# A change to a kernel

A Trainium2 kernel in raw Bass for eight cores. Each change is traced through the code before it is run; then its result is given, and at the end why.

## The inputs

From the reference program:

~~~python
kernel_name = 'mk_vit_tower_cls_d2_tok_img512_r4_559c61'
~~~

The reference program's inputs, by name, type and shape, before any split over the cores:

~~~text
x: float32 [8, 32, 32, 29]
cls_tok: float32 [1, 1, 128]
L0_tok_W: float32 [29, 128]
L0_attn_Wq: float32 [128, 512]
L0_attn_Wk: float32 [128, 512]
L0_attn_Wv: float32 [128, 1024]
L0_attn_Wo: float32 [1024, 128]
L0_attn_bo: float32 [128]
L0_attn_gamma: float32 [128]
L0_attn_beta: float32 [128]
L0_ffn_W_q: float32 [128, 1024]
L0_ffn_keys: float32 [8, 64, 2, 64]
L0_ffn_down_embed: float32 [16384, 128]
L0_ffn_up_embed: float32 [16384, 128]
L1_attn_kernel: float32 [3, 128, 128]
L1_ffn_r_w1: float32 [128, 32]
L1_ffn_r_b1: float32 [32]
L1_ffn_r_w2: float32 [32, 3]
L1_ffn_r_b2: float32 [3]
L1_ffn_wq0: float32 [128, 128]
L1_ffn_wk0: float32 [128, 128]
L1_ffn_wv0: float32 [128, 128]
L1_ffn_wo0: float32 [128, 128]
L1_ffn_wq1: float32 [128, 128]
L1_ffn_wk1: float32 [128, 64]
L1_ffn_wv1: float32 [128, 64]
L1_ffn_wo1: float32 [128, 128]
L1_ffn_wq2: float32 [128, 128]
L1_ffn_wk2: float32 [128, 16]
L1_ffn_wv2: float32 [128, 16]
L1_ffn_wo2: float32 [128, 128]
~~~

## The kernel

This version passes the check below. Parts that the changes do not touch are left out, as marked.

~~~python
import math
from contextlib import ExitStack
import numpy as np
import concourse.bass as bass
from concourse import mybir
FP32 = mybir.dt.float32
I32 = mybir.dt.int32
FR = mybir.dt.float32r
ALU = mybir.AluOpType
ACT = mybir.ActivationFunctionType
AX = mybir.AxisListType.X
CORES = 8
IMAGES = 2
SEQ = 1025
F = 29
D = 128
H0, K0 = 8, 64
# ... lines 18 to 21 left out
T = 114
NT = 9
SP = T * NT
CH = 342
NC = SP // CH
LAST = SEQ - (NT - 1) * T
BANK = 512
RUN = [TOPK // (i + 1) for i in range(TOPK)]
START = [sum(RUN[:i]) for i in range(TOPK)]
NCAND = sum(RUN)
SINGLES = next(i for i in range(TOPK) if RUN[i] == 1)
REMOVED = -3.0e38
UNITS = H0 * NT
CHUNKS = H0 * NC
STREAM = IMAGES * UNITS
ALL_CHUNKS = IMAGES * CHUNKS
# ... lines 38 to 41 left out
PHASE = 3 * H0
PAIRS = STREAM // 6
# ... lines 44 to 50 left out
PEER_VALUES = 59
HIDDEN_STEP = 3
# ... lines 53 to 58 stand in the diff
OWN_ADDS = (131, 133, 134)
OWN_RSTD = 135
# ... lines 61 to 63 left out
GROUPS = IMAGES * NC
GROUPS_IN = 4
LOOKS_IN = 3 * GROUPS_IN
TILES = IMAGES * NT
POST_STEPS = 31
def block_of(cc):
# ... lines 70 to 75 stand in the diff
    return look_slot(lt // 3) + 8 * (lt % 3)
def post_steps(slot, place):
    found = []
    for g in range(GROUPS - 1):
        k = 3 * (slot - post_slot(g)) + place
# ... lines 81 to 84 left out
SCALED = 12
# ... lines 86 to 183 left out
def vit_kernel(nc, x, cls_tok, W, Wq, Wk, Wv, Wo, bo, gamma, beta, W_q, keys, down, up, qkv,
               r_w1, r_b1, r_w2, r_b2, wq, wk, wv, wo, pe, out):
    ctx = ExitStack()
    with ctx:
        def sb(name, shape, dt=FP32):
            return ctx.enter_context(nc.sbuf_tensor(name, shape, dt))
        def signal(name):
            return ctx.enter_context(nc.semaphore(name))
        ps = ctx.enter_context(nc.psum_tensor("ps", [128, 8 * BANK], FP32))
        def banks(first, n, p, w):
            return ps[0:p, first * BANK:(first + n) * BANK].rearrange("p (n w) -> p n w", n=n)[:, :, 0:w]
        ident = sb("ident", [128, 128])
# ... lines 196 to 200 left out
        ones1 = sb("ones1", [1, 128])
# ... lines 202 to 208 left out
        w_vo = sb("w_vo", [D, H0, D])
# ... lines 210 to 230 left out
        xnT_look = chosen[:, 0:SP]
# ... lines 232 to 237 left out
        xnT = sb("xnT", [D, SP])
# ... lines 239 to 241 left out
        rst = sb("rst", [T, 4, NT])
        mv_h = sb("mv_h", [T, NT, 2])
# ... lines 244 to 252 stand in the diff
        own_rst = spare[:, 6 * NT:10 * NT].rearrange("p (i t) -> p i t", i=4)
        small = sb("small", [128, 64])
        token_sums = sb("token_sums", [128, 2, 3])
        rowmax = sb("rowmax", [T, UNITS])
        rowsum = sb("rowsum", [T, UNITS])
# ... lines 258 to 264 stand in the diff
            words = (math.prod(shape[1:]) + 7) // 8 * 8
            assert word + words <= arena_words
# ... lines 267 to 278 stand in the diff
        k1T = big[:, SP:2 * SP]
        w_qT = big[:, 0:D]
        v1 = big[0:T, 2 * SP:2 * SP + NT * D].rearrange("p (t n) -> p t n", t=NT)
        o = 2 * SP + NT * D
        pt1 = big[0:T, o:o + 2 * SP].rearrange("p (r k q) -> p r k q", r=2, k=NT)
        o = NT * 256
        o2T = big[:, o:o + 2 * SP].rearrange("p (g s) -> p g s", g=2)
        o += 2 * SP
        p2 = big[0:T, o:o + 8 * CH].rearrange("p (r j q) -> p r j q", r=4, j=2)
        o = max(o + 8 * CH, 2 * SP + NT * D + 4 * SP)
        q_even, o = place("q_even", o, [T, 4, SP], FR)
        q_odd = nc.alloc_sbuf_tensor_at("q_odd", [T, 4, SP], FR, offset=nc.lookup_mloc(rings).addr)
        q_head = (q_even, q_odd)
        head_rows = (slice(0, 64), slice(64, T))
        k4, o = place("k4", o, [128, 4, SP], FR)
# ... lines 294 to 300 stand in the diff
        cand = stage[0:T, 0:2 * NE_HEADS * NCAND].rearrange("p (r h c) -> p r h c", r=2, h=NE_HEADS)
        left = stage[0:T, 2 * NE_HEADS * NCAND:4 * NE_HEADS * NCAND].rearrange("p (r h c) -> p r h c", r=2, h=NE_HEADS)
# ... lines 303 to 305 left out
        wexp = sb("wexp", [T, IMAGES, NT, NCAND])
        hexp = sb("hexp", [T, IMAGES, NT, NCAND])
        wexpT = stage[0:NCAND, 0:SP]
# ... lines 309 to 315 left out
        pool_setup = signal("pool_setup")
# ... lines 317 to 332 left out
        high_done = signal("high_done")
# ... lines 334 to 342 left out
        probT_sb = signal("probT_sb")
        pv_done = signal("pv_done")
        oT_ready = signal("oT_ready")
        oproj_done = signal("oproj_done")
        y_added = signal("y_added")
        over_sums_ready = signal("over_sums_ready")
# ... lines 349 to 369 left out
        own_wexpT_ps = signal("own_wexpT_ps")
# ... lines 371 to 376 stand in the diff
        ksum_ready = signal("ksum_ready")
# ... lines 378 to 419 left out
        tokens_sb = signal("tokens_sb")
# ... lines 421 to 426 left out
        def _(sp):
# ... lines 428 to 430 left out
            def load_image(b):
# ... lines 432 to 435 left out
                sp.dma_start(xin[0:LAST, NT - 1, :], xb[T * (NT - 1) - 1:SEQ - 1, :]).then_inc(x_loaded, 16)
# ... lines 437 to 440 left out
            def load(dst, src):
                NLOAD[0] += 16
                sp.dma_start(dst, src).then_inc(loaded, 16)
# ... lines 444 to 447 left out
            def load_late(dst, src):
                NLATE[0] += 16
                sp.dma_start(dst, src).then_inc(late_loaded, 16)
# ... lines 451 to 468 left out
            def move(i, dst, src, from_rows):
                n = pairs_before(i) % STAGED
                sp.dma_start(dst.bitcast(FP32), src[from_rows, n, :].bitcast(FP32)).then_inc(moved[n], 16)
            def move_keys(i, pair, c):
                if pair >= 4:
                    sp.wait_ge(score_ps, 2 * PHASE + 6 * (pair - 4) + 6)
# ... lines 475 to 492 left out
            def load_routes():
                sp.wait_ge(routes_free, 1)
                for i, nkv in enumerate(KV_OPTS):
                    sp.dma_start(w_all[:, i, 0:D], wq[i]).then_inc(routes_loaded, 16)
                    for hh in range(H1):
# ... lines 498 to 501 left out
                        sp.dma_start(wo_all[32 * (hh % 4):32 * (hh % 4) + K1, i, hh // 4, :],
                                     wo[i][hh * K1:(hh + 1) * K1, :]).then_inc(routes_loaded, 16)
            def finish():
# ... lines 505 to 509 left out
                sp.dma_start(out[T * (NT - 1):SEQ, :], y[0:LAST, NT - 1, :]).then_inc(stored, 16)
# ... lines 511 to 515 left out
        def _(pool):
            nc.gpsimd.memset(xin[:], 0.0).then_inc(xin_zero, 1)
# ... lines 518 to 525 stand in the diff
            nc.gpsimd.affine_select(out=sum_row[:].rearrange("p (j c) -> p j c", c=32),
                                    in_=sum_row[:].rearrange("p (j c) -> p j c", c=32),
# ... lines 528 to 533 left out
            nc.gpsimd.iota(rank_i[:], pattern=[[-T, NT]], base=RANK0,
                           channel_multiplier=-1).then_inc(pool_setup, 1)
            done = [0]
            def link(ins):
                done[0] += 1
                ins.then_inc(pool_seq, 1)
                pool.wait_ge(pool_seq, done[0])
            def candidates(n, parts=(0, 1)):
# ... lines 542 to 551 left out
                if 1 in parts:
                    w = TOPK - SINGLES
                    nc.gpsimd.tensor_tensor(sums[:, :, START[SINGLES]:NCAND], sx[:, :, SINGLES:TOPK],
                                            sy[:, :, 0:1].broadcast_to([T, NE_HEADS, w]),
                                            ALU.add).then_inc(cand_ready, 1)
# ... lines 557 to 559 left out
            def weigh(n):
# ... lines 561 to 564 left out
                nc.gpsimd.tensor_tensor(w, w, marks_, ALU.mult).then_inc(weighed, 1)
            def normalise_weights(n):
                pool.wait_ge(wsum_ready, n + 1)
                w = prob_of(n)
                over = look_over[:, n % 2, :].rearrange("p (g a) -> p g a", a=1)
                nc.gpsimd.tensor_tensor(w, w, over.broadcast_to([T, NE_HEADS, NCAND]),
                                        ALU.mult).then_inc(wnorm_ready, 1)
            def add_values(cc):
                image, c, _ = block_of(cc)
                sum_ = (xn if image else y)[:, 3 * c:3 * c + 3, :]
                pool.wait_ge(y_added, SCALED)
                pool.wait_ge(values_copied, cc - SCALED + 1)
                nc.gpsimd.tensor_tensor(sum_, sum_, value_sb, ALU.add).then_inc(values_added, 1)
            def stream():
                for s in range(STREAM + LAST_SLOTS + 8):
                    cc = s // 3 - 3
# ... lines 581 to 609 left out
            pool.wait_ge(pv_done, ALL_CHUNKS)
            nc.gpsimd.memset(p1ring[:, :, SEQ:SP], 0.0).then_inc(p1_pads, 1)
# ... lines 612 to 620 left out
        def _(act):
            def copy(dst, src):
                return nc.scalar.activation(dst, src, ACT.Copy)
            def normed_T(k, dst, first):
                act.wait_ge(xnT_ps[k], 1)
                copy(dst[:].rearrange("p (c w) -> p c w", c=NC), banks(first, 3, D, CH)).then_inc(xnT_ready[k], 1)
            def summed_T(k, n):
# ... lines 628 to 633 left out
                copy(xnT[:, SEQ:SP], ps[:, (NC - 1) * BANK + SEQ - last_:(NC - 1) * BANK + CH]).then_inc(xnT_ready[k], 1)
            def patches(n):
                act.wait_ge(xT_ps, n)
                copy(xinT.rearrange("p (c w) -> p c w", c=NC), banks(0, 3, F, CH)).then_inc(xT_ready, 1)
            def sims_out(n):
# ... lines 639 to 641 left out
                copy(sims[:, n % 2, :], ps[0:T, 7 * BANK:8 * BANK]).then_inc(sim_sb, 1)
            def look_exp(n):
                act.wait_ge(logit_ready, n + 1)
                nc.scalar.activation(prob_of(n), prob_of(n), ACT.Exp).then_inc(cexp_done, 1)
            def look_hidden(g):
                act.wait_ge(hexp_ps, g + 1)
                tiles = hexp[:, g // NC, 3 * (g % NC):3 * (g % NC) + 3, :]
                copy(tiles.rearrange("p t c -> p (t c)"),
                     ps[0:T, 7 * BANK:7 * BANK + 3 * NCAND]).then_inc(hidden_sb, 1)
            def look_tokens(g):
                act.wait_ge(tokens_ps, NC + g + 1)
                c = g % NC
                copy(xnT_look[:, CH * c:CH * (c + 1)], ps[:, 7 * BANK:7 * BANK + CH]).then_inc(tokens_sb, 1)
# ... lines 655 to 657 left out
            def weights_T(n):
                act.wait_ge(wexpT_ps, n)
                copy(wexpT.rearrange("p (c w) -> p c w", c=NC), banks(3, 3, NCAND, CH)).then_inc(wexpT_sb, 1)
# ... lines 661 to 667 stand in the diff
                    for j in range(3):
                        last = nc.scalar.activation(value_sb[:, j, :], ps[0:T, 7 * BANK + j * D:7 * BANK + (j + 1) * D],
                                                    ACT.Copy, scale=rrec[:, at + j:at + j + 1])
                    last.then_inc(values_copied, 1)
                def high_part(i):
                    _, _, kind, n, c = JOBS[i]
                    if kind == "o":
                        if c >= SCALED:
                            values_out(c)
                        return
                    if kind == "m":
                        act.wait_ge(fuse_ps, c + 1)
                        dst = (w_vT[:], w_vo[:])[c // 2][:, 4 * (c % 2):4 * (c % 2) + 4, :]
                        bank = ps[:, job_bank(i) * BANK:(job_bank(i) + 1) * BANK]
                        copy(dst.rearrange("p h n -> p (h n)"), bank).then_inc(fuse_sb, 1)
# ... lines 683 to 685 left out
                    if kind == "t":
                        act.wait_ge(tokens_ps, c + 1)
                        copy(xnT_peer[:, CH * c:CH * (c + 1)], ps[:, 7 * BANK:7 * BANK + CH]).then_inc(tokens_sb, 1)
# ... lines 689 to 700 left out
                    if kind == "y":
                        act.wait_ge(xnT_ps[2], c + 1)
                        copy(xnT[:, CH * c:CH * (c + 1)], ps[:, 7 * BANK:7 * BANK + CH]).then_inc(xnT_ready[2], 1)
                        return
                    if kind == "w":
                        act.wait_ge(setup_ps, c + 1)
                        half = 4 * 2 * DKEY
                        dst = (look_qT[:, 0:half], look_qT[:, half:2 * half], look_keysT, w_down[:],
                               w_sim[:, 0:BANK], w_sim[:, BANK:2 * BANK])[c]
                        copy(dst, ps[:, 7 * BANK:7 * BANK + dst.shape[1]]).then_inc(setup_sb, 1)
                        return
                    act.wait_ge(job_ps, projections_before(i) + 1)
                    bank = ps[:, job_bank(i) * BANK:(job_bank(i) + 1) * BANK]
# ... lines 714 to 721 stand in the diff
                            earlier = next(k for k in range(i) if is_pair(JOBS[k]) and pairs_before(k) == staged - STAGED)
                            act.wait_ge(moved[staged % STAGED], moved_through(earlier))
                        copy(pair_high[:, staged % STAGED, :], bank[:, 0:CH]).then_inc(high_done, 1)
                for i in jobs_at(-1, 0):
                    high_part(i)
                for s in range(STREAM + LAST_SLOTS):
                    if s < STREAM:
# ... lines 729 to 731 left out
                        copy(ring[:, s % 2, :].rearrange("p (c w) -> p c w", c=NC),
                             banks(0, 3, T, CH)).then_inc(score_sb, 1)
                    for i in jobs_at(s, 0):
                        high_part(i)
# ... lines 736 to 742 stand in the diff
                    if (s - 8) % 3 == 0 and 0 <= c < ALL_CHUNKS:
                        act.wait_ge(pv_done, c + 1)
                        if c >= 2:
                            act.wait_ge(oproj_done, c - 1)
                        copy(oT[:, c % 2, :], ps[:, 6 * BANK:6 * BANK + CH]).then_inc(oT_ready, 1)
# ... lines 748 to 750 left out
                    if 0 <= u < STREAM:
                        c, j = u // 3, u % 3
# ... lines 753 to 763 stand in the diff
                        gelu(0)
            def second_projections():
                act.wait_ge(q1_ps, 1)
                nc.scalar.activation(q1T.rearrange("p (c w) -> p c w", c=NC), banks(0, 3, D, CH),
                                     ACT.Copy, scale=0.125).then_inc(q1_act, 1)
                act.wait_ge(q1_ps, 2)
                copy(k1T.rearrange("p (c w) -> p c w", c=NC), banks(3, 3, D, CH)).then_inc(k1_ready, 1)
                act.wait_ge(q1_ps, 3)
                copy(v1.rearrange("p (c j) d -> p c (j d)", c=NC), banks(0, 3, T, 3 * D)).then_inc(q1_act, 1)
            def look_and_attend():
                left = TILES - LOOKS_IN
                for s in range(NT + 1):
                    u = s - 1
                    if 0 <= u:
# ... lines 778 to 780 left out
                        copy(pt1[:, u % 2, :, :].rearrange("p (i k) q -> p i (k q)", i=NC),
                             banks(3, 3, T, CH)).then_inc(p1T_sb, 1)
                    if s < NT:
# ... lines 784 to 786 left out
                        nc.scalar.activation(p1ring[:, s % 2, 0:SEQ], ps[0:T, 0:SEQ], ACT.Exp,
                                             bias=rowmax[:, s:s + 1], scale=1.0,
                                             accum_out=rowsum[:, s:s + 1]).then_inc(p1_ready, 1)
# ... lines 790 to 799 left out
            def routed_setup():
# ... lines 801 to 804 left out
                for i, (kind, g, c) in enumerate(BUILDS):
# ... lines 806 to 808 left out
                    dst = qk_high[:, "qk".index(kind), CH * c:CH * (c + 1)]
                    src = ps[:, i % BUILD_BANKS * BANK:i % BUILD_BANKS * BANK + CH]
                    if kind == "q":
                        copy(dst, src).then_inc(build_high, 1)
# ... lines 813 to 815 left out
            def result_chunk(gc):
                g, c = gc // NC, gc % NC
                act.wait_ge(pv3_quad, (gc + 1) * NT)
                copy(o2T[:, g, CH * c:CH * (c + 1)], ps[:, 6 * BANK:6 * BANK + CH]).then_inc(o3_sb, 1)
            def routed_attention():
                for m in range(QUADS + 1):
                    if m < QUADS:
                        kk = LAST if m % NT == NT - 1 else T
                        for n in (2 * m, 2 * m + 1):
# ... lines 825 to 827 left out
                            nc.scalar.activation(p2[0:kk, n % 4, :, :], banks(pair_banks("score", n, 0), 2, kk, CH),
                                                 ACT.Exp).then_inc(p3_ready, 1)
                    if m > 0 and m % NT == 0:
                        result_chunk(m // NT - 1)
            def load(dst, src):
                NLOAD[0] += 16
                act.dma_start(dst, src).then_inc(loaded, 16)
# ... lines 835 to 846 left out
            copy(w_qT, ps[:, 7 * BANK:7 * BANK + D]).then_inc(q1_act, 1)
# ... lines 848 to 852 left out
        def _(dve):
            dve.wait_ge(pool_setup, 2)
# ... lines 855 to 862 left out
            def link(ins):
                done[0] += 1
                ins.then_inc(dve_seq, 1)
                dve.wait_ge(dve_seq, done[0])
# ... lines 867 to 941 left out
            def own_step(s, place):
                if s == OWN_WEIGHTS and place == 0:
                    expert_weights(1)
                elif s in OWN_ADDS and place == 0:
                    c = OWN_ADDS.index(s)
                    tiles = h[:, 3 * c:3 * c + 3, :].rearrange("p t d -> p (t d)")
                    dve.wait_ge(own_eout_ps, c + 1)
                    nc.vector.tensor_tensor(tiles, ps[0:T, 7 * BANK:7 * BANK + 3 * D], tiles,
                                            ALU.add).then_inc(own_added, 1)
# ... lines 951 to 959 left out
                elif s in OWN_NORM and place == 0:
                    c = OWN_NORM.index(s)
                    dve.wait_ge(dve_seq, own_done[0])
                    for t in range(3 * c, 3 * c + 3):
                        last = nc.vector.tensor_scalar(y[:, t, :], h[:, t, :], mv_h[:, t, 0:1], rst_h[:, 0, t:t + 1],
                                                       ALU.subtract, ALU.mult)
                    last.then_inc(xn_ready[2], 1)
            own_done = [0]
            def post_step(g, k):
                sum_, res = ((y, h), (xn, h_new))[g // NC]
                first, end = 3 * (g % NC), 3 * (g % NC) + 3
                def of(v):
                    return v[:, first:end, :]
                def thrice(v):
                    return v[:].rearrange("p (a n) -> p a n", a=1).broadcast_to([T, 3, D])
                if k == 0:
                    through = CHUNKS * (g // NC) + H0 * (g % NC + 1)
                    if through <= SCALED:
# ... lines 978 to 983 stand in the diff
                    for t in range(first, end):
                        last = nc.vector.bn_stats(stats[:, t, :], (sum_ if k == 0 else res)[:, t, :])
                elif k <= 12:
                    last = rstd_step(k - 1, POST_EPS, first, end)
                elif k == 13:
                    last = normalise(sum_, sum_, first, end)
                elif k == 14:
                    dve.wait_ge(late_loaded, NLATE[0])
                    last = nc.vector.tensor_tensor(of(sum_), of(sum_), thrice(gamma_t), ALU.mult)
                elif k == 15:
                    last = nc.vector.tensor_tensor(of(sum_), of(sum_), thrice(beta_t), ALU.add)
# ... lines 995 to 998 left out
                else:
                    normalise(sum_, res, first, end).then_inc(look_ready, 1)
                    return
                post_done[g] = counted(last)
            post_done = [0] * GROUPS
            def stream():
                dve.wait_ge(loaded, NLOAD[0])
                nc.vector.tensor_tensor(y[:], xn[:], over_tiles(bo_t), ALU.add)
                def rest(i):
                    n = pairs_before(i) % STAGED
                    dve.wait_ge(high_done, projections_before(i) + 1)
                    nc.vector.tensor_tensor(pair_rest[:, n, :], ps[:, job_bank(i) * BANK:job_bank(i) * BANK + CH],
                                            pair_high[:, n, :].bitcast(FP32), ALU.subtract).then_inc(rest_done, 1)
                for i in jobs_at(-1, 0):
                    if is_pair(JOBS[i]):
# ... lines 1014 to 1023 stand in the diff
                        post_step(g, k)
# ... lines 1025 to 1027 left out
                        if is_pair(JOBS[i]):
                            rest(i)
# ... lines 1030 to 1036 stand in the diff
                            last = nc.vector.scalar_tensor_tensor(
                                y[:, 3 * c + j, :], ps[0:T, 7 * BANK + j * D:7 * BANK + (j + 1) * D],
                                rrec[:, at + j:at + j + 1], y[:, 3 * c + j, :], ALU.mult, ALU.add)
# ... lines 1040 to 1042 left out
                    own_step(s, 1)
                    if s < STREAM:
# ... lines 1045 to 1054 stand in the diff
                        post_step(g, k)
                    own_step(s, 2)
# ... lines 1057 to 1111 left out
            def weight_sums(n):
                dve.wait_ge(weighed, n + 1)
                link(nc.vector.reduce_sum(look_sum[:, n % 2, :], prob_of(n), axis=AX))
                nc.vector.reciprocal(look_over[:, n % 2, :], look_sum[:, n % 2, :]).then_inc(wsum_ready, 1)
# ... lines 1116 to 1128 left out
            def expert_weights(n):
                dve.wait_ge(gelu_done, n)
                dve.wait_ge(heads_added, n * NT)
                nc.vector.tensor_tensor(wexp[:, n - 1, :, :], wexp[:, n - 1, :, :], hexp[:, n - 1, :, :],
                                        ALU.mult).then_inc(wexp_ready, 1)
# ... lines 1134 to 1144 left out
            def look_and_attend():
                left = TILES - LOOKS_IN
                for s in range(NT + 2):
# ... lines 1148 to 1152 left out
                    if 0 <= u < NT:
                        link(nc.vector.reciprocal(rrec[:, u:u + 1], rowsum[:, u:u + 1]))
                        dve.wait_ge(o1_ps, u + 1)
                        nc.vector.tensor_scalar(y[:, u, :], ps[0:T, 6 * BANK:6 * BANK + D], rrec[:, u:u + 1], None,
                                                ALU.mult).then_inc(o1_read, 1)
# ... lines 1158 to 1263 left out
            def stage_max(stage):
                p, c = stage // NC, stage % NC
                tiles = slice(6 * c, 6 * c + 6)
                def of(v):
                    return v[:].rearrange("p (g n) -> p g n", g=4)[:, 2 * p:2 * p + 2, tiles]
# ... lines 1269 to 1286 left out
            def ring_step(kind, n, c):
                r = RING.index((kind, n, c))
                dve.wait_ge(ring_ps, r + 1)
                bank = ps[:, 7 * BANK:8 * BANK]
# ... lines 1291 to 1301 left out
                elif kind == "sum":
                    over = small[0:T, 20:20 + 3 * 4]
# ... lines 1304 to 1311 left out
                else:
                    tiles = (slice(None), slice(3 * n, 3 * n + 3), slice(None))
# ... lines 1314 to 1341 left out
        def _(pe_):
            def mm(out_, lhsT, rhs, start=True, stop=True):
                return nc.tensor.matmul(out_, lhsT, rhs, start=start, stop=stop)
            def look_weights(c):
# ... lines 1346 to 1350 left out
                if c < 2:
                    for n in range(4):
                        at = (4 * c + n) * 128
# ... lines 1354 to 1373 left out
            def tokens_T(src, width, first=0):
                for t in range(NT):
                    at = (first + t // 3) * BANK + (t % 3) * T
                    last = nc.tensor.transpose(ps[0:width, at:at + T], src[:, t, :], ident[0:T, 0:T])
                return last
            def by_token(first, xT_, rhs):
                for t in range(NT):
                    at = (first + t // 3) * BANK + (t % 3) * D
# ... lines 1382 to 1403 left out
            def fuse_weights(i, c):
# ... lines 1405 to 1407 left out
                for n in range(4):
                    hh = 4 * (c % 2) + n
                    dst = ps[:, first + n * D:first + (n + 1) * D]
# ... lines 1411 to 1415 left out
            def stream():
                def wait_bank(i):
                    before = i - 1
                    kind, c = JOBS[before][2], JOBS[before][4]
                    if kind == "o" and c >= SCALED:
                        pe_.wait_ge(values_copied, c - SCALED + 1)
# ... lines 1422 to 1425 left out
                    elif kind == "t":
                        pe_.wait_ge(tokens_sb, c + 1)
                    elif kind == "x":
                        pe_.wait_ge(tokens_sb, NC + c + 1)
# ... lines 1430 to 1441 left out
                    elif kind == "v":
                        pe_.wait_ge(high_done, projections_before(before) + 1)
                    else:
                        pe_.wait_ge(rest_done, pairs_before(before) + 1)
                def own_job(kind, c):
                    tiles = range(3 * c, 3 * c + 3)
# ... lines 1448 to 1466 left out
                def job(i):
# ... lines 1468 to 1470 left out
                    if kind == "o":
                        pe_.wait_ge(oT_ready, c + 1)
                        for j in range(3):
                            at = 7 * BANK + j * D
# ... lines 1475 to 1489 left out
                    if kind == "t":
                        if c == 0:
                            pe_.wait_ge(next_ready, 1)
                        for j in range(3):
                            last = nc.tensor.transpose(ps[:, 7 * BANK + T * j:7 * BANK + T * (j + 1)],
                                                       xn[:, 3 * c + j, :], ident[0:T, 0:T])
                        last.then_inc(tokens_ps, 1)
                        return
                    bank = ps[:, job_bank(i) * BANK:(job_bank(i) + 1) * BANK]
                    if kind == "v":
# ... lines 1500 to 1508 stand in the diff
                        last = mm(bank[:, 0:CH], w_k0[:, 2 * K0 * p:2 * K0 * (p + 1)], src[:, CH * c:CH * (c + 1)])
                    else:
                        image, c, head = block_of(2 * n)
# ... lines 1512 to 1517 stand in the diff
                    job(i)
                for s in range(STREAM + LAST_SLOTS):
                    if s < STREAM:
# ... lines 1521 to 1537 left out
                    cc, j = s // 3 - 2, s % 3
                    if 0 <= cc < ALL_CHUNKS:
                        image, c_, head = block_of(cc)
                        if j == 0:
                            pe_.wait_ge(probT_sb, 3 * cc + 3)
                            if cc >= 1:
                                pe_.wait_ge(oT_ready, cc)
# ... lines 1545 to 1554 stand in the diff
                        job(i)
                    u = s - 2
                    if 0 <= u < STREAM:
# ... lines 1558 to 1570 stand in the diff
                pe_.wait_ge(p3_ready, 2 * m + 2)
                if m == 0:
                    pe_.wait_ge(ring_read, through_ring("v", NC - 1, 0))
                if kt == 0 and gc >= 1:
                    pe_.wait_ge(o3_sb, gc)
                for j in range(4):
                    last = mm(ps[32 * j:32 * j + 32, 6 * BANK:6 * BANK + CH],
                              v2[0:kk, kt, 4 * (gc // NC) + j, :], p2[0:kk, 2 * (m % 2) + j // 2, j % 2, :],
                              start=(kt == 0), stop=(kt == NT - 1))
                last.then_inc(pv3_quad, 1)
            def look_hidden(g):
                for j in range(3):
                    t = 3 * (g % NC) + j
                    at = 7 * BANK + j * NCAND
# ... lines 1585 to 1595 left out
            def second_projections():
                pe_.wait_ge(xnT_ready[2], NC)
                three_chunks(0, w_a1[:, 0, :], xnT).then_inc(q1_ps, 1)
                three_chunks(3, w_a1[:, 1, :], xnT).then_inc(q1_ps, 1)
                pe_.wait_ge(q1_act, 1)
                by_token(0, xnT, w_a1[:, 2, :]).then_inc(q1_ps, 1)
                pe_.wait_ge(q1_act, 2)
            def look_and_attend():
                left = TILES - LOOKS_IN
                pe_.wait_ge(k1_ready, 1)
                for s in range(NT + 2):
# ... lines 1607 to 1613 left out
                    if 0 <= u < NT:
# ... lines 1615 to 1619 left out
                        for kt in range(NT):
                            at = (3 + kt // 3) * BANK + (kt % 3) * T
                            last = nc.tensor.transpose(ps[0:T, at:at + T], p1ring[:, u % 2, T * kt:T * (kt + 1)],
                                                       ident[0:T, 0:T])
                        last.then_inc(p1T_ps, 1)
                    u = s - 2
                    if 0 <= u < NT:
                        pe_.wait_ge(p1T_sb, u + 1)
                        if u >= 1:
                            pe_.wait_ge(o1_read, u)
                        for kt in range(NT):
                            last = mm(ps[0:T, 6 * BANK:6 * BANK + D], pt1[:, u % 2, kt, :], v1[:, kt, :],
                                      start=(kt == 0), stop=(kt == NT - 1))
                        last.then_inc(o1_ps, 1)
                    if s + 1 < left:
                        if s == HIDDEN_STEP + 1:
                            pe_.wait_ge(hidden_sb, GROUPS)
                        if s == 0:
                            pe_.wait_ge(values_copied, ALL_CHUNKS - SCALED)
                        if s == TOKENS_STEP + 1:
                            pe_.wait_ge(tokens_sb, NC + GROUPS)
# ... lines 1641 to 1645 left out
                    if s == HIDDEN_STEP:
                        pe_.wait_ge(sim_sb, LOOKS + 2 * s + 4)
                        look_hidden(GROUPS - 2)
                        pe_.wait_ge(hidden_sb, GROUPS - 1)
                        look_hidden(GROUPS - 1)
            def row_sums():
                pe_.wait_ge(sim_sb, 2 * TILES)
                nc.tensor.transpose(ps[:, 7 * BANK:7 * BANK + D], w_a1[:, 0, :], ident[:]).then_inc(q1_ps, 1)
                normed_T(3, 0)
                pe_.wait_ge(xsum_ready, 1)
                mm(ps[:, 6 * BANK:6 * BANK + 1], w_a1[:, 1, :], small[:, 8:9]).then_inc(ksum_ps, 1)
                pe_.wait_ge(ksum_ready, 1)
                pe_.wait_ge(q1_act, 3)
                mm(ps[:, 6 * BANK:6 * BANK + 1], w_qT, small[:, 6:7]).then_inc(ksum_ps, 1)
# ... lines 1660 to 1663 left out
            def routed_setup():
                normed_T(4, 0)
                pe_.wait_ge(mean_ready, 1)
                mm(ps[0:RH, 6 * BANK:6 * BANK + 1], rw1[:], small[:, 9:10]).then_inc(r1_ps, 1)
                pe_.wait_ge(r1_ready, 1)
                mm(ps[0:1, 7 * BANK:7 * BANK + 3], small[0:RH, 10:11], rw2[:]).then_inc(r2_ps, 1)
                pe_.wait_ge(onehot, 1)
                mm(ps[:, 6 * BANK:6 * BANK + 3], ones1[:], small[0:1, 50:53]).then_inc(onehot_ps, 1)
                pe_.wait_ge(wsel_ready, 1)
                for i, (kind, g, c) in enumerate(BUILDS):
# ... lines 1674 to 1676 left out
                    mm(ps[:, i % BUILD_BANKS * BANK:i % BUILD_BANKS * BANK + CH], w,
                       xnT[:, CH * c:CH * (c + 1)]).then_inc(build_ps, 1)
# ... lines 1679 to 1685 left out
            def pair_max(u, part):
                pair_free(PAIRED.index(("max", u, part)))
                g, t, first = u // NT, u % NT, pair_banks("max", u, part)
                for j in range(2):
                    at = (first + j) * BANK
                    last = mm(ps[0:T, at:at + CH], q_head[j][:, g, T * t:T * (t + 1)], k4[0:T, g, CH * part:CH * (part + 1)])
                last.then_inc(max_ps, 1)
            def pair_scores(n):
                gc, kt = n // 2 // NT, n // 2 % NT
# ... lines 1695 to 1698 left out
                for j in range(2):
                    at = (first + j) * BANK
                    last = mm(ps[0:kk, at:at + CH], k4[0:T, g, T * kt:T * kt + kk], q_head[j][:, g, CH * c:CH * (c + 1)])
                last.then_inc(s3_ps, 1)
            def ring_item(kind, n, c):
# ... lines 1704 to 1706 left out
                bank = ps[:, 7 * BANK:8 * BANK]
# ... lines 1708 to 1772 left out
def kernel(**inputs):
# ... lines 1774 to 1777 left out
    for name in _INS + ['position_table']:
        a = position_table() if name == 'position_table' else np.ascontiguousarray(inputs[name])
        arrays[f"in_{name}"] = a
        shape = (IMAGES,) + a.shape[1:] if name == 'x' else a.shape
# ... lines 1782 to 1784 left out
    last = a[19:]
# ... lines 1786 to 1791 left out
~~~

## The check

Each version is built for the chip and then run in the instruction-level simulator with its race detector on. The run must end, and the outputs must be finite and agree with the reference within bounds. A version can fail by a data race, a semaphore race, a deadlock, NaN or inf, wrong values, a read of memory that it has not written, or a refusal by the build. The simulator fills memory that was never written with NaN and refuses most reads of bytes that still belong to an earlier tile. The race detector takes semaphore waits and drains, with what follows from them, as order. Queue order serves between TensorE's matmuls and transposes, except in the row-tile case below; on another engine it does not order a compute instruction's write after an earlier compute instruction's read, whatever the distance. It also counts as data races, when nothing orders them, two engines on one PSUM bank and 32-partition quadrant, reads included; two matmuls from different row tiles of one tiling mode into one bank and quadrant; and two Pool instructions in which different Q7 cores both read or both write the same 16 partitions, the cores being counted from each operand's start partition. A wait on an engine's compute instruction covers its earlier compute instructions. Most reads of SBUF or PSUM bytes last written under another tensor's name are refused, padding included.

## Change 1, to the kernel above

~~~diff
--- before.py
+++ after.py
@@ -53,6 +53,10 @@
 TOKENS_STEP = 1
 LAST_SLOTS = 12
 GELU_SLOT = 101
+KEYS = 128
+KT = (SEQ - 1) // KEYS
+MASK_ROW = SP + 2 * IMAGES * CHUNKS
+FIRST_VALUES = (24, 95)
 OWN_WEIGHTS = 126
 OWN_WEIGHTS_T = (127, 128, 129)
 OWN_EXPERTS = (130, 132, 133)
@@ -70,6 +74,8 @@
     return cc // CHUNKS, cc % CHUNKS // H0, cc % H0
 def post_slot(g):
     return PHASE * (g + 1) + 7
+def first_key_slot(g):
+    return PHASE * (g + 1) + 4
 def look_slot(g):
     return post_slot(g) + 12
 def tile_slot(lt):
@@ -244,9 +250,17 @@
         rst_h = sb("rst_h", [T, 1, NT])
         mv_y = sb("mv_y", [T, NT, 2])
         rst_y = sb("rst_y", [T, 1, NT])
-        rings = sb("rings", [T, 5, SP])
-        ring = rings[:, 0:2, :]
-        mring = rings[:, 2:5, :]
+        rings = sb("rings", [T, 2 * SP + 3 * MASK_ROW])
+        ring = rings[:, 0:2 * SP].rearrange("p (r w) -> p r w", r=2)
+        mask_rows = rings[:, 2 * SP:].rearrange("p (r w) -> p r w", r=3)
+        def mrow(u):
+            return mask_rows[:, u % 3, 2 * (u // 3):2 * (u // 3) + SEQ]
+        def first_key(g):
+            return mask_rows[:, :, 2 * H0 * g:2 * H0 * (g + 1)].rearrange("p j (h a) -> p j h a", a=2)[:, :, :, 0]
+        first_over = sb("first_over", [T, 3, H0])
+        first_T = sb("first_T", [H0, CH])
+        first_token = sb("first_token", [D, H0, H0 + 1])
+        first_value = sb("first_value", [H0, IMAGES, D])
         xinT = ring[0:F, 0, :]
         spare = xin[:].rearrange("p t f -> p (t f)")
         own_stats = spare[:, 0:6 * NT].rearrange("p (t n) -> p t n", t=NT)
@@ -258,7 +272,7 @@
         rrec = sb("rrec", [T, UNITS])
         stage = sb("stage", [128, 2048])
         oT = sb("oT", [D, 2, CH])
-        arena_words = 28420
+        arena_words = 26680
         arena = nc.lookup_mloc(sb("arena", [128, arena_words])).addr
         def place(name, word, shape, dt=FP32):
             word = (word + 7) // 8 * 8
@@ -267,12 +281,12 @@
             return nc.alloc_sbuf_tensor_at(name, shape, dt, offset=arena + 4 * word), word + words
         big, o = place("big", 0, [128, 17424])
         k_all, o = place("k_all", 0, [128, H0, SP], FR)
-        v_all, o = place("v_all", o, [T, H0, NT, D])
+        v_all, o = place("v_all", o, [KEYS, H0, KT, D])
         q_high, o = place("q_high", o, [128, 4, CH], FR)
         q_rest, o = place("q_rest", o, [128, 4, CH], FR)
         pair_rest, o = place("pair_rest", o, [128, STAGED, CH], FR)
         pair_high = nc.alloc_sbuf_tensor_at("pair_high", [128, STAGED, CH], FR, offset=nc.lookup_mloc(base_).addr)
-        pt_whole, o = place("pt_whole", o, [T, 2, NT * CH])
+        pt_whole, o = place("pt_whole", o, [KEYS, 2, KT * CH])
         xnT_peer, o = place("xnT_peer", o, [D, SP])
         w_vT = chosen[:, 0:H0 * D].rearrange("p (h n) -> p h n", h=H0)
         q1T = big[:, 0:SP]
@@ -294,7 +308,7 @@
         qk_high, o = place("qk_high", o, [128, 2, SP], FR)
         mpad, o = place("mpad", o, [T, 4, NT, 128])
         p1ring, o = place("p1ring", o, [T, 2, SP])
-        both, o = place("both", o, [T, NT, D])
+        both = nc.alloc_sbuf_tensor_at("both", [T, NT, D], FP32, offset=nc.lookup_mloc(rings).addr + 4 * 4 * SP)
         v2, o = place("v2", o, [T, NT, H1, 32])
         top = sb("top", [T, 2, 2, NE_HEADS, TOPK])
         sims = sb("sims", [T, 2, NE_HEADS * NKEYS])
@@ -371,6 +385,14 @@
         own_wexpT_sb = signal("own_wexpT_sb")
         own_eout_ps = signal("own_eout_ps")
         own_added = signal("own_added")
+        first_over_ready = signal("first_over_ready")
+        first_T_ps = signal("first_T_ps")
+        first_T_sb = signal("first_T_sb")
+        first_ps = signal("first_ps")
+        first_added = signal("first_added")
+        first_token_ready = signal("first_token_ready")
+        first_value_ps = signal("first_value_ps")
+        first_value_sb = signal("first_value_sb")
         q1_ps = signal("q1_ps")
         q1_act = signal("q1_act")
         k1_ready = signal("k1_ready")
@@ -518,8 +540,8 @@
             nc.gpsimd.memset(marks[:], 0.0)
             nc.gpsimd.memset(ident[:], 0.0)
             nc.gpsimd.memset(sum_row[:], 0.0)
-            nc.gpsimd.memset(ones1[:], 1.0)
-            nc.gpsimd.memset(mring[:, :, SEQ:SP], 0.0).then_inc(pool_setup, 1)
+            nc.gpsimd.memset(first_token[:], 0.0)
+            nc.gpsimd.memset(ones1[:], 1.0).then_inc(pool_setup, 1)
             pool.wait_ge(pool_setup, 1)
             nc.gpsimd.affine_select(out=ident[:], in_=ident[:], compare_op=ALU.not_equal, fill=1.0,
                                     base=0, pattern=[[-1, 128]], channel_multiplier=1)
@@ -661,7 +683,7 @@
             def stream():
                 def values_out(cc):
                     at = 3 * cc % UNITS
-                    act.wait_ge(over_sums_ready, cc - SCALED + 1)
+                    act.wait_ge(over_sums_ready, cc + 1)
                     act.wait_ge(oproj_done, cc + 1)
                     if cc > SCALED:
                         act.wait_ge(values_added, cc - SCALED)
@@ -714,8 +736,8 @@
                     if kind == "v":
                         if n >= H0:
                             act.wait_ge(pv_done, 2 * H0 + n - H0 + 1)
-                        copy(v_all[:, n % H0, 3 * c:3 * c + 3, :].rearrange("p t d -> p (t d)"),
-                             bank[0:T, 0:3 * D]).then_inc(high_done, 1)
+                        tiles = v_all[:, n % H0, 3 * c:min(3 * c + 3, KT), :].rearrange("p t d -> p (t d)")
+                        copy(tiles, bank[:, 0:tiles.shape[1]]).then_inc(high_done, 1)
                     else:
                         staged = pairs_before(i)
                         if staged >= STAGED:
@@ -736,7 +758,7 @@
                     u = s - 1
                     if 0 <= u < STREAM:
                         act.wait_ge(masked, u + 1)
-                        nc.scalar.activation(mring[:, u % 3, 0:SEQ], mring[:, u % 3, 0:SEQ], ACT.Exp,
+                        nc.scalar.activation(mrow(u), mrow(u), ACT.Exp,
                                              bias=rowmax[:, u % UNITS:u % UNITS + 1], scale=-1.0,
                                              accum_out=rowsum[:, u % UNITS:u % UNITS + 1]).then_inc(prob_ready, 1)
                     c = (s - 8) // 3
@@ -753,11 +775,19 @@
                         act.wait_ge(probT_ps, u + 1)
                         if j == 0 and c >= 2:
                             act.wait_ge(pv_done, c - 1)
-                        dst = pt_whole[:, c % 2, :].rearrange("p (i k q) -> p i k q", i=NC, k=3)
+                        dst = pt_whole[:, c % 2, :].rearrange("p (i k q) -> p i k q", i=2, k=4)
                         copy(dst[:, :, :, T * j:T * (j + 1)],
-                             banks(3, 3, T, CH).rearrange("p i (k q) -> p i k q", k=3)).then_inc(probT_sb, 1)
+                             banks(3, 2, KEYS, 4 * T).rearrange("p i (k q) -> p i k q", k=4)).then_inc(probT_sb, 1)
                     for i in jobs_at(s, 2):
                         high_part(i)
+                    if s in FIRST_VALUES:
+                        n = FIRST_VALUES.index(s)
+                        act.wait_ge(first_value_ps, n + 1)
+                        copy(first_value[:, n, :], ps[0:H0, 5 * BANK:5 * BANK + D]).then_inc(first_value_sb, 1)
+                    for g in range(GROUPS):
+                        if s == first_key_slot(g):
+                            act.wait_ge(first_T_ps, g + 1)
+                            copy(first_T[:], ps[0:H0, 5 * BANK:5 * BANK + CH]).then_inc(first_T_sb, 1)
                     for t in look_exps(s):
                         look_exp(t)
                     if s == GELU_SLOT:
@@ -978,6 +1008,11 @@
                         dve.wait_ge(y_added, through)
                     else:
                         dve.wait_ge(values_added, through - SCALED)
+                    dve.wait_ge(first_ps, g + 1)
+                    tiles = of(sum_).rearrange("p t d -> p (t d)")
+                    nc.vector.tensor_tensor(tiles, ps[0:T, 5 * BANK:5 * BANK + 3 * D], tiles,
+                                            ALU.add).then_inc(first_added, 1)
+                    dve.wait_ge(first_added, g + 1)
                 else:
                     dve.wait_ge(dve_seq, post_done[g])
                 if k == 0 or k == 17:
@@ -1014,10 +1049,26 @@
                         rest(i)
                 for s in range(STREAM + LAST_SLOTS):
                     early = s // 3 - 2
-                    if s % 3 == 0 and SCALED <= early < ALL_CHUNKS:
+                    if s % 3 == 0 and 0 <= early < ALL_CHUNKS:
                         at = 3 * early % UNITS
                         dve.wait_ge(prob_ready, 3 * early + 3)
                         nc.vector.reciprocal(rrec[:, at:at + 3], rowsum[:, at:at + 3]).then_inc(over_sums_ready, 1)
+                        if early % H0 == H0 - 1:
+                            g = early // H0
+                            over = rrec[:, PHASE * (g % NC):PHASE * (g % NC + 1)].rearrange("p (h j) -> p j h", j=3)
+                            dve.wait_ge(over_sums_ready, early + 1)
+                            if g >= 1:
+                                dve.wait_ge(first_T_ps, g)
+                            nc.vector.tensor_tensor(first_over[:], first_key(g), over,
+                                                    ALU.mult).then_inc(first_over_ready, 1)
+                    if s + 1 in FIRST_VALUES:
+                        n = FIRST_VALUES.index(s + 1)
+                        if n == 1:
+                            dve.wait_ge(tokens_sb, NC)
+                            dve.wait_ge(first_value_ps, 1)
+                        src = (xnT, xnT_peer)[n]
+                        nc.vector.tensor_copy(first_token[:, :, 0], src[:, 0:1].broadcast_to([D, H0])
+                                              ).then_inc(first_token_ready, 1)
                     for t, step in look_steps(s):
                         look_step(t, step)
                     for g, k in post_steps(s, 0):
@@ -1030,7 +1081,6 @@
                     cc = s // 3 - 3
                     if s % 3 == 0 and 0 <= cc < SCALED:
                         at = 3 * cc % UNITS
-                        link(nc.vector.reciprocal(rrec[:, at:at + 3], rowsum[:, at:at + 3]))
                         dve.wait_ge(oproj_done, cc + 1)
                         c = block_of(cc)[1]
                         for j in range(3):
@@ -1045,10 +1095,10 @@
                         dve.wait_ge(score_sb, s + 1)
                         if s >= 3:
                             dve.wait_ge(probT_ps, s - 2)
-                        link(nc.vector.tensor_scalar(mring[:, s % 3, 0:SEQ], ring[:, s % 2, 0:SEQ], 0.0,
+                        link(nc.vector.tensor_scalar(mrow(s), ring[:, s % 2, 0:SEQ], 0.0,
                                                      MASKED * math.sqrt(K0), ALU.is_equal, ALU.mult))
                         nc.vector.tensor_tensor_reduce(
-                            out=mring[:, s % 3, 0:SEQ], in0=ring[:, s % 2, 0:SEQ], in1=mring[:, s % 3, 0:SEQ],
+                            out=mrow(s), in0=ring[:, s % 2, 0:SEQ], in1=mrow(s),
                             scale=-1.0 / math.sqrt(K0), scalar=3.0e38, op0=ALU.add, op1=ALU.min,
                             accum_out=rowmax[:, s % UNITS:s % UNITS + 1]).then_inc(masked, 1)
                     for g, k in post_steps(s, 2):
@@ -1500,9 +1550,9 @@
                         if (n, c) == (0, 0):
                             pe_.wait_ge(fuse_sb, 4)
                         src = xnT_peer if n >= H0 else xnT
-                        for j in range(3):
-                            t = 3 * c + j
-                            last = mm(bank[0:T, j * D:(j + 1) * D], src[:, T * t:T * (t + 1)], w_vo[:, n % H0, :])
+                        for t in range(3 * c, min(3 * c + 3, KT)):
+                            last = mm(bank[:, t % 3 * D:(t % 3 + 1) * D], src[:, 1 + KEYS * t:1 + KEYS * (t + 1)],
+                                      w_vo[:, n % H0, :])
                     elif kind == "k":
                         p = n % 4
                         src = xnT_peer if n >= 4 else xnT
@@ -1512,6 +1562,30 @@
                         src = xnT_peer if image else xnT
                         last = mm(bank[:, 0:CH], w_q0[:, K0 * head:K0 * (head + 2)], src[:, CH * c:CH * (c + 1)])
                     last.then_inc(job_ps, 1)
+                def first_values(n):
+                    pe_.wait_ge(first_token_ready, n + 1)
+                    if n == 1:
+                        pe_.wait_ge(first_added, NC)
+                    tokens = first_token[:].rearrange("p h a -> p (h a)")
+                    for hh in range(H0):
+                        last = mm(ps[0:H0, 5 * BANK:5 * BANK + D], tokens[:, H0 * hh:H0 * (hh + 1)], w_vo[:, hh, :],
+                                  start=(hh == 0), stop=(hh == H0 - 1))
+                    last.then_inc(first_value_ps, 1)
+                def first_keys_T(g):
+                    pe_.wait_ge(first_over_ready, g + 1)
+                    pe_.wait_ge(first_value_sb, g // NC + 1)
+                    if g >= 1:
+                        pe_.wait_ge(first_added, g)
+                    for j in range(3):
+                        at = 5 * BANK + T * j
+                        last = nc.tensor.transpose(ps[0:H0, at:at + T], first_over[:, j, :], ident[0:T, 0:T])
+                    last.then_inc(first_T_ps, 1)
+                def first_keys(g):
+                    pe_.wait_ge(first_T_sb, g + 1)
+                    for j in range(3):
+                        at = 5 * BANK + D * j
+                        last = mm(ps[0:T, at:at + D], first_T[:, T * j:T * (j + 1)], first_value[:, g // NC, :])
+                    last.then_inc(first_ps, 1)
                 def wait_moved(i):
                     pe_.wait_ge(moved[pairs_before(i) % STAGED], moved_through(i))
                 for i in jobs_at(-1, 0):
@@ -1545,10 +1619,10 @@
                             if c_ == 0:
                                 last_v = job_of("v", H0 * image + head, NC - 1)
                                 pe_.wait_ge(high_done, projections_before(last_v) + 1)
-                        for kt in range(3 * j, 3 * j + 3):
+                        for kt in range(3 * j, min(3 * j + 3, KT)):
                             last = mm(ps[:, 6 * BANK:6 * BANK + CH], v_all[:, head, kt, :],
                                       pt_whole[:, cc % 2, CH * kt:CH * (kt + 1)],
-                                      start=(kt == 0), stop=(kt == NT - 1))
+                                      start=(kt == 0), stop=(kt == KT - 1))
                         if j == 2:
                             last.then_inc(pv_done, 1)
                     for i in jobs_at(s, 1):
@@ -1558,13 +1632,20 @@
                         pe_.wait_ge(prob_ready, u + 1)
                         if u >= 1:
                             pe_.wait_ge(probT_sb, u)
-                        for kt in range(NT):
-                            at = (3 + kt // 3) * BANK + (kt % 3) * T
-                            last = nc.tensor.transpose(ps[0:T, at:at + T], mring[:, u % 3, T * kt:T * (kt + 1)],
+                        for kt in range(KT):
+                            at = (3 + kt // 4) * BANK + (kt % 4) * T
+                            last = nc.tensor.transpose(ps[:, at:at + T], mrow(u)[:, 1 + KEYS * kt:1 + KEYS * (kt + 1)],
                                                        ident[0:T, 0:T])
                         last.then_inc(probT_ps, 1)
                     for i in jobs_at(s, 2):
                         job(i)
+                    if s in FIRST_VALUES:
+                        first_values(FIRST_VALUES.index(s))
+                    for g in range(GROUPS):
+                        if s == first_key_slot(g):
+                            first_keys_T(g)
+                        if s == first_key_slot(g) + 1:
+                            first_keys(g)
             def values(m):
                 gc, kt = m // NT, m % NT
                 kk = LAST if kt == NT - 1 else T
~~~

### Trace

1. Hunks in order.
- Constants: KEYS=128, KT=8, MASK_ROW=1026+96=1122, FIRST_VALUES=(24, 95). first_key_slot(g)=24(g+1)+4.
- `rings` becomes 5418 words, with shifted `mrow` views. New: first_over, first_T, first_token, first_value.
- Arena shrinks to 26680. v_all and pt_whole are cut to 8 key tiles of 128, and `both` moves into `rings`.
- Eight semaphores are added. The Pool memset of the mring pads goes and one of first_token comes.
- ACT: the over_sums_ready count, v copies, exp on mrow, probT from banks 3 and 4, two new copies out of bank 5.
- DVE: an add from bank 5 in post_step k=0, reciprocals for all chunks, first_over, first_token.
- PE: v jobs, PV, transposes by 128 keys, and first_values, first_keys_T and first_keys in bank 5.

2. Arena fit. k_all takes 8208 words, v_all 8192 (16400), q_high and q_rest 2736 (19136). STAGED stands in a left-out line. With 3, pair_rest ends at 20168, pt_whole (5472) at 25640 and xnT_peer (1032) at 26672, against 26680. The late chain is k4 to 15520, qk_high 17576, mpad 22184, p1ring 24240, and v2 with eight heads 26544. Both fit. `both` starts at word 4104 of `rings`, exactly where q_odd ends, and ends at 5256 of 5418.

3. Do the shifted mask rows keep the first keys? Unit u starts at 2*(u//3) in row u%3. Unit 0 writes 0..1024 and unit 3 writes 2..1026, so element 0 survives. Unit 143 starts at 94 and ends at 1119, below 1122. first_key(1) takes elements 16, 18..30, the starts of chunks 8..15. The last keys read by the transposes are 1+128*7..1024, all written, so the removed pad memset has no reader in the printed stream.

4. Transposes: at=(3+kt//4)*512+(kt%4)*114, and the widest ends at 456. ACT reads `banks(3, 2, KEYS, 4 * T)` as i=2, k=4, matching kt=4i+k. PV at j=0, 1, 2 takes kt 0..2, 3..5, 6..7 and stops at KT-1. v job c=2 writes t=6, 7 into columns 0..255, and its copy is two tiles wide. All agree.

5. Does first_token select one head? Tokens sit at flat 9h. Slice 8hh..8hh+7 contains 9hh only, at column hh. The accumulated [8,128] result is each head's value. Pool's zeros come before the pool_setup increments, and DVE waits for 2. The second write waits `first_value_ps, 1`, which closes its WAR. DVE's first read of xnT follows score_sb waits, which cover the earlier ACT copy.

6. Reciprocals. The linked one is gone. For cc=0 the new one runs at s=6 and its use comes at s=9. Is the same-engine RAW closed? The linked mask instructions at s=6..8 come later on DVE, and their waits cover it. Group g uses columns 24*(g%3), laid out (h j), the same as 3*early%72. `dve.wait_ge(over_sums_ready, early + 1)` closes the last chunk. ACT's cc+1 matches increments that now begin at chunk 0.

7. Bank 5 for g=0: values at s=24, ACT copy at 24, first_over at s=27, transposes at 28 after first_value_sb 1, ACT copy at 28, matmuls at 29 after first_T_sb 1, DVE add at post_slot 31 after first_ps 1. For g=1, first_keys_T waits first_added 1. Image 1's value at s=95 waits first_added 3, met in slot 79, and g=3 at slot 100 waits first_value_sb 2. No cycle appears. The first_T overwrite is covered by first_T_ps g+1, later in PE order than first_keys(g-1). The K=8 matmuls all start at row 0, and DVE takes one PSUM input.

8. The add: `tiles` from sum_ follow the values_added or y_added wait, and `dve.wait_ge(first_added, g + 1)` orders bn_stats behind it. Groups come in order, so the count is exact.

9. Who uses bank 5 after the last group? For g=5, first_over is at s=147, transposes at 148, matmuls at 149. DVE's add belongs to post_slot(5)=151 or later; how group 5 is stepped is in left-out lines. It waits `values_added` 36 and first_ps 6, then reads bank 5 on partitions 0..113 and raises first_added to 6.

10. Which PE wait covers that read? The stream waits first_added g, at most 5, and NC=3. No printed PE line asks for 6. After the stream, second_projections has `pe_.wait_ge(xnT_ready[2], NC)`, then `three_chunks(0, ...)`, then `three_chunks(3, w_a1[:, 1, :], xnT)`, which fills banks 3, 4 and 5. ACT reads them back as `banks(3, 3, D, CH)`. Does xnT_ready[2] carry DVE past the add? It comes from the "y" jobs, fed by DVE's OWN_NORM steps. Those slots are left out. OWN_RSTD is 135, and about a dozen steps at three places a slot would put them near 140, before 151. The last oT_ready (48) comes from ACT's slot 149, whose DVE knowledge reaches the first_over multiply of slot 147. Even a wait on values_copied 36 leads to values_added 35 and over_sums_ready 48, neither of them behind the add.

11. Before the change, bank 5's last stream reader was ACT's probT copy of unit 143, and PE's PV wait `probT_sb, 3 * cc + 3` covered it. The new last reader is on DVE, and that wait says nothing about it. The Trainium skill's PSUM page makes TensorE against VectorE on one bank and quadrant a collision, even at different addresses. PE queue order does not order DVE. The calls between stream() and second_projections are left out, so an unseen wait could still order the two.

12. Moved storage: p1ring's pads follow pv_done 48, so pt_whole's readers are done. v2 covers part of xnT_peer, whose projection readers precede the last PV. The writers of `both` are left out; it is disjoint from q_odd.

13. Weighing: formulas, views and mid-stream handshakes close. The open place is the hand-over of bank 5 from DVE's group-5 add to PE's k1 projection, with no printed wait on first_added 6. The forecast is a data race in PSUM bank 5. What could rescue the version is a late OWN_NORM slot or an unseen wait.

Verdict before the run: it fails with a data race (chance of passing: 36 in 100).

### Result

The version failed with a data race.

~~~text
PsumBankConflict: PSUM bank conflict (core 0): DVE READ(ps) and the earlier PE WRITE(ps) both use PSUM bank 5, partitions 0-31, and nothing orders them: the earlier instruction is PE instruction #2961 and engine DVE is only synchronized with PE instructions through #2955.
Prior Instruction I-11308 :  PE Matmult out=[dt.float32@ps_set+2560:[[4096, 128], [1, 342]]] in=[dt.float32@xnT_set+684:[[1026, 128], [1, 342]], dt.float32@w_a1_set+128:[[384, 128], [1, 128]]] start_tensor_calc=True stop_tensor_calc=True tile_size=(128, 128) tile_position=(0, 0)  update:S[q1_ps]++1
Current Instruction I-6197 : DVE TensorTensor wait:S[first_ps]>=6 out=[dt.float32@xn_set+768:[[1152, 114], [1, 384]]] in=[dt.float32@ps_set+2560:[[4096, 114], [1, 384]], dt.float32@xn_set+768:[[1152, 114], [1, 384]]] op=AluOpType.add  update:S[first_added]++1
~~~

## Trying a fix

Step 10 found this: DVE's group-5 add, `first_ps>=6`, read bank 5 after PE #2961, the third matmul of `three_chunks(3, ...)`, had written it, with DVE synchronized only through #2955. PE needs `first_added` to reach `GROUPS`, 6, before that projection.

~~~diff
--- before.py
+++ after.py
@@ -1678,4 +1678,5 @@
                 pe_.wait_ge(xnT_ready[2], NC)
                 three_chunks(0, w_a1[:, 0, :], xnT).then_inc(q1_ps, 1)
+                pe_.wait_ge(first_added, GROUPS)
                 three_chunks(3, w_a1[:, 1, :], xnT).then_inc(q1_ps, 1)
                 pe_.wait_ge(q1_act, 1)
~~~

The sixth `first_added` follows DVE's last read of bank 5 before that projection, so the k1 matmuls come after it. DVE's synchronization stops at #2955, before both projections, so that add needs nothing held back by the new wait and no cycle should form. No space or count changes. The remaining risk is a fault hidden later, most likely around the moved `both` or the shifted arena, whose writers are left out. Chance of passing: 82 in 100.

The patched version passed the check.

The run confirms that the wait on `first_added` 6 orders the k1 projection behind DVE's group-5 add, its last read of bank 5 before that projection, and that it closes no cycle; the patched version was not run on a chip. The wait cures the fault. It stands before all three k1 matmuls, so those into banks 3 and 4 are held too, though only the third writes bank 5. No part of the change is lost.

## Why change 1 failed

The deciding rule, in the message and on the Trainium skill's PSUM page, is that TensorE and VectorE must be ordered per bank and quadrant. In the earlier kernel ACT's probT copy was the last stream reader of bank 5, and PE's `probT_sb` wait of 144 covered it. By that page an overlap on a chip raises a collision error and mostly spoils the read, and an early overwrite also replaces the addends.

The trace in hindsight. The forecast was right, by the true cause. Steps 9 to 11 decided it.

Step 3 mixes two ways of counting: in unit 143 "starts at 94 and ends at 1119", 1119 is the exclusive slice end. Counted inclusively, as its "0..1024" is, the last word is 94+1024 = 1118, inside 1122 either way.

Step 10 guessed "near 140" for the OWN_NORM slots, and steps 9 to 11 left unseen calls open. The result settles that no wait there carried PE past the add. Step 2 assumed STAGED is 3 and step 12 left the writers of `both` open. The patched version keeps both layouts and passes, which clears them in the simulator.

To carry over. When a change gives a PSUM bank a new last reader on another engine, find the next phase's first write to that bank and check that it is ordered after the reader's last read, by a wait on the reader's final count or through other waits. Waits on the counts between rounds do not give that order.
